# A change to a kernel

A Trainium2 kernel in Tile for eight cores. Each change is traced through the code before it is run; then its result is given, and at the end why.

## The inputs

From the reference program:

~~~python
kernel_name = 'mk_seq_preln_d1_jaxref_r8_dd3721'
_drawn_inputs = setup_float32
def setup_float32(seed: int=0):
    np.random.seed(seed)
    _w = jnp.asarray
    def _L0_attn_setup():
        import jax, jax.numpy as jnp
        import numpy as np
        B, L, D_IN, D_OUT, H, WIN = (1, 256, 128, 128, 16, 64)
        D_H = D_OUT // H
        key = jax.random.key(0)
        ks = jax.random.split(key, 5)
        s = 0.02
        return {'x': jax.random.normal(ks[0], (B, L, D_IN), dtype=jnp.float32), 'Wq': jax.random.normal(ks[1], (D_IN, D_OUT), dtype=jnp.float32) * s, 'Wk': jax.random.normal(ks[2], (D_IN, D_OUT), dtype=jnp.float32) * s, 'Wv': jax.random.normal(ks[3], (D_IN, D_OUT), dtype=jnp.float32) * s, 'Wo': jax.random.normal(ks[4], (D_OUT, D_IN), dtype=jnp.float32) * s}
    _L0_attn_in = _L0_attn_setup()
    def _L0_ffn_setup():
        import jax, jax.numpy as jnp
        import numpy as np
        TOP_K = 2
        CAPACITY_FACTOR = 1.0
        key = jax.random.key(0)
        ks = jax.random.split(key, 4)
        sl, bs, hs, ffn, E = (256, 8, 128, 512, 8)
        x = jax.random.normal(ks[0], (sl, bs, hs), dtype=jnp.float32)
        w_router = jax.random.normal(ks[1], (hs, E), dtype=jnp.float32) * 0.02
        w1 = jax.random.normal(ks[2], (E, hs, ffn), dtype=jnp.float32) * 0.02
        w2 = jax.random.normal(ks[3], (E, ffn, hs), dtype=jnp.float32) * 0.02
        bias = jnp.zeros((1, 1, hs), dtype=jnp.float32)
        return {'x': x, 'w_router': w_router, 'w1': w1, 'w2': w2, 'bias': bias}
    _L0_ffn_in = _L0_ffn_setup()
    _d = {'L0_attn_x': _L0_attn_in['x'], 'L0_attn_Wq': _L0_attn_in['Wq'], 'L0_attn_Wk': _L0_attn_in['Wk'], 'L0_attn_Wv': _L0_attn_in['Wv'], 'L0_attn_Wo': _L0_attn_in['Wo'], 'L0_ffn_w_router': _L0_ffn_in['w_router'], 'L0_ffn_w1': _L0_ffn_in['w1'], 'L0_ffn_w2': _L0_ffn_in['w2'], 'L0_ffn_bias': _L0_ffn_in['bias']}
    _x0 = _d['L0_attn_x']
    _d['L0_attn_x'] = jax.random.normal(jax.random.fold_in(jax.random.key(0), 1), (8, 1024, 128), dtype=_x0.dtype)
    del _x0
    return _d
def setup_float32(seed=0):
    import zlib
    import numpy as np
    out = dict(_drawn_inputs(seed))
    spreads = {'L0_ffn_bias': (0.0, 0.1)}
    factors = {'L0_attn_Wq': 8.0,
     'L0_attn_Wk': 8.0,
     'L0_attn_Wv': 8.0,
     'L0_attn_Wo': 7.971,
     'L0_ffn_w_router': 5.303,
     'L0_ffn_w1': 4.756,
     'L0_ffn_w2': 4.689}
    for name, (base, spread) in spreads.items():
        noise = np.random.default_rng([zlib.crc32(name.encode()), seed]).standard_normal(out[name].shape)
        drawn = base * np.exp(spread * noise) if base else spread * noise
        out[name] = jnp.asarray(drawn.astype(out[name].dtype))
    for name, factor in factors.items():
        out[name] = (out[name] * factor).astype(out[name].dtype)
    return out
def setup_inputs():
    return {k: jnp.asarray(v).astype(jnp.bfloat16) for k, v in setup_float32(0).items()}
~~~

## The kernel

This version passes the check below. Parts that the changes do not touch are left out, as marked.

~~~python
import ml_dtypes
import numpy as np
import concourse.bass as bass
from concourse import mybir
F32 = mybir.dt.float32
BF16 = mybir.dt.bfloat16
F16 = mybir.dt.float16
ALU = mybir.AluOpType
AF = mybir.ActivationFunctionType
AX = mybir.AxisListType
CORES = ("core_a", "core_b", "hbm")
SSCALE = 2.0**-16
def input_shard_spec():
    return {"L0_attn_x": (CORES, None, None)}
def _consts():
    p = np.arange(128)
    s = p // 32
    i = p % 32
    ident = np.eye(128)
    selT = (i[:, None] == i[None, :]).astype(np.float32)
    c = np.arange(96)
    age = c[None, :] - i[:, None]
    tri = np.where((age >= 0) & (age < 64), 0.0, -30000.0)
    tri4 = np.tile(tri, (1, 4))
    hm = np.repeat(((p // 8) % 4)[:, None] == np.arange(4)[None, :], 32, axis=1)
    vm = np.repeat(s[:, None] == np.arange(4)[None, :], 8, axis=1)
    ca = np.concatenate([ident, selT, tri4, hm, vm], 1).astype(np.float16)
    iota = np.tile((1000 + np.arange(128))[None, :], (128, 1))
    lstrict = (p[:, None] < p[None, :]).astype(np.float32)
    cb = np.concatenate([lstrict, iota], 1).astype(np.float16)
    tb = np.tile(-1e-6 * np.arange(8), (128, 2))
    cf = tb.astype(np.float32)
    sones = (((np.arange(32) // 8)[None, :] == s[:, None]) * SSCALE).astype(ml_dtypes.bfloat16)
    lt = np.repeat((np.arange(8)[None, :] < np.arange(8)[:, None]), 8, axis=1)
    j = np.arange(192)
    ok = (j[None, :] > p[:, None]) & (j[None, :] <= p[:, None] + 64)
    fm = np.where(np.stack([ok & (j[None, :] >= 64), ok] + [ok] * 6), 0.0, -1.0)
    fm = fm.reshape(4, 2, 128, 192).transpose(0, 2, 1, 3).reshape(4, 128, 384)
    return ca, cb, cf, sones, lt.astype(np.float32), fm.astype(np.float32)
def kernel(tc, ins, outs):
    nc = tc.nc
    x, out = ins["L0_attn_x"], outs[0]
    pid = nc.sync.partition_id()
    ca_d, cb_d, cf_d, so_d, lt_d, fm_d = [nc.inline_tensor(a, name=f"cst{k}") for k, a in enumerate(_consts())]
    Q = range(4)
    ET = mybir.EngineType
    with (
        tc.tile_pool(name="w", bufs=1) as wp,
        tc.tile_pool(name="act", bufs=1) as ap,
        tc.tile_pool(name="tmp", bufs=2) as tp,
        tc.tile_pool(name="psb", bufs=2, space=bass.MemoryType.PSUM) as pb,
        tc.tile_pool(name="psa", bufs=2, space=bass.MemoryType.PSUM) as pa,
        tc.tile_pool(name="pss", bufs=2, space=bass.MemoryType.PSUM) as pss,
    ):
        big = lambda: pb.tile([128, 2, 512], F32, name="big")
        accb = lambda: pa.tile([128, 512], F32, name="accb")
        sm = lambda: pss.tile([128, 512], F32, name="sm")
        sm16 = lambda: pss.tile([128, 1024], F16, name="sm16", tag="sm")
        xv = x[0].rearrange("(q p c) d -> p q c d", q=4, c=2)
        xsa = ap.tile([128, 4, 2, 128], BF16, name="xs")
        xs = [xsa[:, q] for q in Q]
        ca = wp.tile([128, 800], F16, name="ca")
        cf = wp.tile([128, 16], F32, name="cf")
        cb = wp.tile([128, 256], F16, name="cb")
        sones = wp.tile([128, 32], BF16, name="sones")
        wqkv = [wp.tile([128, 128], BF16, name=f"wqkv{k}") for k in range(4)]
        wr = wp.tile([128, 8], BF16, name="wr")
        bias = wp.tile([128, 128], BF16, name="bias")
        lt = wp.tile([128, 64], F32, name="lt")
        w1 = wp.tile([128, 8, 512], BF16, name="w1")
        w2 = wp.tile([128, 8, 4, 128], BF16, name="w2")
        nc.sync.dma_start(out=xs[0], in_=xv[:, 0])
        nc.scalar.dma_start(out=ca[:, 0:128], in_=ca_d[:, 0:128])
        nc.sync.dma_start(out=xs[1], in_=xv[:, 1])
        nc.scalar.dma_start(out=wqkv[0][:], in_=ins["L0_attn_Wq"][:, :])
        nc.sync.dma_start(out=wqkv[1][:], in_=ins["L0_attn_Wk"][:, :])
        nc.scalar.preload_act_table_set("natural_log_exp_and_others")
        nc.sync.dma_start(out=wqkv[2][:], in_=ins["L0_attn_Wv"][:, :])
        nc.sync.dma_start(out=ca[:, 128:800], in_=ca_d[:, 128:800])
        nc.sync.dma_start(out=xs[2], in_=xv[:, 2])
        nc.sync.dma_start(out=xs[3], in_=xv[:, 3])
        nc.sync.dma_start(out=sones[:], in_=so_d[:, :])
        nc.sync.dma_start(out=wqkv[3][:], in_=ins["L0_attn_Wo"][:, :])
        nc.sync.dma_start(out=wr[:], in_=ins["L0_ffn_w_router"][:, :])
        nc.sync.dma_start(out=cf[:], in_=cf_d[:, :])
        nc.sync.dma_start(out=cb[:], in_=cb_d[:, :])
        nc.sync.dma_start(out=bias[:], in_=ins["L0_ffn_bias"][0].broadcast_to([128, 128]))
        nc.sync.dma_start(out=lt[:], in_=lt_d[bass.ds(pid, 1), :].broadcast_to([128, 64]))
        for e2 in range(2):
            es = slice(4 * e2, 4 * e2 + 4)
            nc.sync.dma_start(out=w1[:, es], in_=ins["L0_ffn_w1"][es].rearrange("e h f -> h e f"))
        for e2 in range(2):
            es = slice(4 * e2, 4 * e2 + 4)
            nc.sync.dma_start(out=w2[:, es], in_=ins["L0_ffn_w2"][es].rearrange("e (f c) h -> f e c h", c=4))
        ident, selT, tri4 = ca[:, 0:128], ca[:, 128:256], ca[:, 256:640]
        hm = ca[:, 640:768].rearrange("p (s i) -> p s i", s=4)
        vm = ca[:, 768:800].rearrange("p (s d) -> p s d", s=4)
        lstrict, iota = cb[:, 0:128], [cb[:, 128:192], cb[:, 192:256]]
        ones = wp.tile([128, 128], F16, name="ones")
        mhalf = wp.tile([128, 2], F32, name="mhalf")
        nc.gpsimd.memset(mhalf[:], -0.5)
        eps = wp.tile([128, 1], F32, name="eps")
        nc.vector.memset(eps[:], 1e-5)
        nc.vector.memset(ones[:], 1.0)
        def bn(src):
            st = tp.tile([128, 2, 6], F32, name="st", bufs=4)
            mv = tp.tile([128, 2, 2], F32, name="mv", bufs=8)
            for c in range(2):
                nc.vector.bn_stats(out=st[:, c], in_=src[:, c])
            for c in range(2):
                nc.vector.bn_aggr(out=mv[:, c], in_=st[:, c])
            return mv
        def rstd_act(mv):
            r = tp.tile([128, 2], F32, name="rstd", bufs=8)
            nc.scalar.activation(r[:], mv[:, :, 1], AF.Ln, bias=eps[:])
            nc.scalar.activation(r[:], r[:], AF.Exp, scale=-0.5)
            return r
        def rstd_pool(mv):
            r = tp.tile([128, 2], F32, name="rstd", bufs=8)
            nc.gpsimd.tensor_scalar(out=r[:], in0=mv[:, :, 1], scalar1=1e-5, scalar2=None, op0=ALU.add)
            nc.gpsimd.tensor_tensor(out=r[:], in0=r[:], in1=mhalf[:], op=ALU.pow)
            return r
        def normalize(src, dst, mv, r):
            for c in range(2):
                nc.vector.tensor_scalar(
                    out=dst[:, c], in0=src[:, c], scalar1=mv[:, c, 0:1], scalar2=r[:, c : c + 1],
                    op0=ALU.subtract, op1=ALU.mult,
                )
        qT = [ap.tile([128, 320], F16, name=f"qT{q}") for q in Q]
        kx = [ap.tile([128, 8, 4, 32], F16, name=f"kx{q}") for q in Q]
        vx = [ap.tile([128, 8, 4, 4, 8], F16, name=f"vx{q}") for q in Q]
        kT = [ap.tile([128, 256], F16, name=f"kT{q}") for q in Q]
        vc = [ap.tile([128, 8, 4, 8], F16, name=f"vc{q}") for q in Q]
        xnT = [ap.tile([128, 256], F16, name=f"xnT{q}") for q in Q]
        nc.gpsimd.memset(qT[3][:, 256:320], 0.0)
        S = {}
        zr = wp.tile([128, 512], F16, name="zr")
# ... lines 138 to 141 left out
        def h_bn(q):
            S["mv", q] = bn(xs[q])
        def h_rs(q):
            S["r", q] = rstd_act(S["mv", q])
        def h_norm(q):
            xn = tp.tile([128, 2, 128], F16, name="xn", bufs=3)
            normalize(xs[q], xn, S["mv", q], S["r", q])
            S["xn", q] = xn
        def h_T(q):
            ps = sm16()
            for c in range(2):
                nc.tensor.transpose(ps[:, c * 128 : (c + 1) * 128], S["xn", q][:, c], ident)
            S["hps", q] = ps
        def h_xt(q):
            nc.vector.tensor_copy(
                out=xnT[q][:].rearrange("p (t c) -> p c t", c=2),
                in_=S["hps", q][:, 0:256].rearrange("p (c t) -> p c t", c=2),
            )
        def h_qk(q):
            ps = sm()
            S["qk", q] = ps
            nc.tensor.matmul(ps[:, 0:256], wqkv[0][:], xnT[q][:], start=True, stop=True)
            nc.tensor.matmul(ps[:, 256:512], wqkv[1][:], xnT[q][:], start=True, stop=True)
        def h_cp(q):
            ps = S["qk", q]
            nc.scalar.copy(kT[q][:], ps[:, 256:512])
            nc.scalar.copy(qT[q][:, 0:256], ps[:, 0:256])
            if q:
                nc.gpsimd.tensor_copy(out=qT[q - 1][:, 256:320], in_=qT[q][:, 0:64])
        def h_kx(q, lo=0, n=8):
            sh = [128, n, 4, 32]
            nc.vector.tensor_tensor(
                out=kx[q][:, lo : lo + n],
                in0=kT[q][:].rearrange("p (b i) -> p b i", i=32)[:, lo : lo + n].unsqueeze(2).broadcast_to(sh),
                in1=hm.unsqueeze(1).broadcast_to(sh), op=ALU.mult,
            )
        def h_v(q):
            ps = sm()
            for b in range(8):
                for s in range(4):
                    nc.tensor.matmul(
                        ps[32 * s : 32 * s + 32, 32 * b : 32 * b + 32], xnT[q][:, 32 * b : 32 * b + 32],
                        wqkv[2][:].rearrange("p (g s d) -> p g s d", g=4, s=4)[:, :, s], start=True, stop=True,
                    )
            S["v", q] = ps
        def h_vc(q, dve=False):
            ps = S["v", q]
            if dve:
                nc.vector.tensor_copy(out=vc[q][:].rearrange("p b g d -> p (b g d)"), in_=ps[:, 0:256])
            else:
                nc.scalar.copy(vc[q][:].rearrange("p b g d -> p (b g d)"), ps[:, 0:256])
        def h_vx(q):
            sh = [128, 32, 4, 8]
            nc.vector.tensor_tensor(
                out=vx[q][:].rearrange("p b g s d -> p (b g) s d"),
                in0=vc[q][:].rearrange("p b g d -> p (b g) d").unsqueeze(2).broadcast_to(sh),
                in1=vm.unsqueeze(1).broadcast_to(sh), op=ALU.mult,
            )
# ... lines 200 to 203 left out
        def sc(G, gp):
            q, u = divmod(G, 2)
            ps = big()
            S["sc", G, gp] = ps
            for gg in range(2):
                r = quads[2 * gp + gg]
                nc.tensor.matmul(
                    ps[:, gg, 0:384].rearrange("p (j k c) -> p j k c", j=4, k=3)[:, :, 0:3:2],
                    selT[r], tri2[r], start=True, stop=False, skip_group_check=True,
                )
            for j in range(4):
                b = 4 * u + j
                for gg in range(2):
                    r = quads[2 * gp + gg]
                    nc.tensor.matmul(
                        ps[:, gg, j * 96 : (j + 1) * 96], kx[q][r, b].rearrange("p s i -> p (s i)"),
                        qT[q][r, b * 32 : b * 32 + 96], start=False, stop=True, skip_group_check=True,
                    )
        def ex_(G, gp):
            P = tp.tile([128, 2, 384], BF16, name="P", bufs=6)
            nc.scalar.activation(P[:], S["sc", G, gp][:, :, 0:384], AF.Exp, scale=8.0**-0.5)
            S["P", G, gp] = P
        def pv(G):
            q, u = divmod(G, 2)
            Ps = [S["P", G, 0], S["P", G, 1]]
            if G == 0:
                acc[0] = accb()
            if u == 1 and q < 3:
                acc[q + 1] = accb()
            for j in range(4):
                b = 4 * u + j
                gb = 8 * q + b
                for qq in (q, q + 1):
                    lo, hi = max(32 * gb, 256 * qq), min(32 * gb + 96, 256 * qq + 256)
                    if lo >= hi or qq > 3:
                        continue
                    for k in range(2):
                        for g in range(4):
                            lhsT = vx[q][:, b, g].rearrange("p s d -> p (s d)") if k == 0 else sones[:]
                            oo = k * 256 - 256 * qq
                            nc.tensor.matmul(
                                acc[qq][quads[g], lo + oo : hi + oo], lhsT,
                                Ps[g // 2][:, g % 2, j * 96 + lo - 32 * gb : j * 96 + hi - 32 * gb],
                                start=(first[qq] < 4), stop=False, skip_group_check=True,
                            )
                            first[qq] += 1
        def warm(q, n):
            for k in range(n):
                nc.tensor.matmul(acc[q][:], zr[:, 0:128], zr[:], start=False, stop=False, skip_group_check=True)
        x2a = ap.tile([128, 4, 2, 128], F32, name="x2")
        xfa = ap.tile([128, 4, 2, 128], F16, name="xf")
        qva = ap.tile([128, 64, 2], F16, name="qv")
        x2, xf = [x2a[:, q] for q in Q], [xfa[:, q] for q in Q]
        sel = ap.tile([128, 4, 2, 8], F16, name="sel")
        lg = ap.tile([128, 4, 2, 8], F32, name="lg")
        m8 = ap.tile([128, 4, 2, 8], F32, name="m8")
        OHa = ap.tile([128, 4, 2, 8, 64], F16, name="OH")
        OH = [OHa[:, q] for q in Q]
        def p_ls(q):
            ls = tp.tile([128, 256], F32, name="ls", bufs=3)
            S["ls", q] = ls
            nc.scalar.activation(ls[:], acc[q][:, 256:512], AF.Ln)
            nc.scalar.activation(ls[:], ls[:], AF.Exp, scale=-1.0)
        def p_ctx(q):
            ls = S["ls", q]
            ctx = ap.tile([128, 256], F16, name=f"ctx{q}")
            nc.vector.scalar_tensor_tensor(
                out=ctx[:], in0=acc[q][:, 0:256], scalar=SSCALE, in1=ls[:], op0=ALU.mult, op1=ALU.mult
            )
            S["ctx", q] = ctx
        okr = ap.tile([128, 4, 256], F16, name="okr")
        bad = ap.tile([128, 1], mybir.dt.int32, name="bad")
        def p_chk(q):
            pr = tp.tile([128, 256], F32, name="pr")
            nc.vector.scalar_tensor_tensor(
                out=pr[:], in0=S["ls", q][:], scalar=2.0**60, in1=acc[q][:, 256:512], op0=ALU.min, op1=ALU.mult
            )
            nc.gpsimd.tensor_scalar(out=pr[:], in0=pr[:], scalar1=1.0, scalar2=None, op0=ALU.subtract)
            nc.gpsimd.tensor_tensor(out=pr[:], in0=pr[:], in1=pr[:], op=ALU.mult)
            nc.gpsimd.tensor_scalar(out=okr[:, q], in0=pr[:], scalar1=0.0025, scalar2=None, op0=ALU.is_le)
        def r_ok():
            ps = sm()
            for q in Q:
                nc.tensor.matmul(ps[:, 0:256], ones[:], okr[:, q], start=(q == 0), stop=(q == 3))
            nc.vector.tensor_reduce(out=bad[:], in_=ps[:, 0:256], axis=AX.X, op=ALU.min)
        def r_bad(redo):
            rv = nc.values_load(bad[0:1, 0:1], min_val=0, max_val=512)
            with tc.If(rv < 512):
                t1 = lambda n, shape, dt=F16: tp.tile([128, *shape], dt, name="bd" + n, bufs=1)
                B = big()
                qa, ka, na = t1("qa", [1024]), t1("ka", [1088]), t1("na", [1088])
                qq, kq, nq = t1("qq", [256]), t1("kq", [320]), t1("nq", [320])
                km, fm, v = t1("km", [4, 320]), t1("fm", [2, 192], F32), t1("v", [2, 128])
                sc_, mx, E = t1("sc", [4, 192], F32), t1("mx", [4], F32), t1("E", [4, 192])
                su, PT, cx, cT = t1("su", [4], F32), t1("PT", [2, 512]), t1("cx", [128]), t1("cT", [256])
                xsq, x2q, xfq, xfT = t1("xs", [2, 128]), t1("x2", [2, 128], F32), t1("xf", [2, 128]), t1("xT", [256])
                st, mv, r = t1("st", [2, 6], F32), t1("mv", [2, 2], F32), t1("r", [2], F32)
                lgq, mq, sq, qq2 = t1("lg", [16], F32), t1("m8", [16], F32), t1("se", [16]), t1("q2", [16, 2])
                tr = B[:, 1].bitcast(F16)
                with tc.For_i(0, 1):
                    nc.vector.memset(ka[:, 0:64], 0.0)
                    nc.vector.memset(na[:, 0:64], 0.0)
                    for q in Q:
                        nc.vector.tensor_copy(out=qa[:, 256 * q : 256 * q + 256], in_=qT[q][:, 0:256])
                        nc.vector.tensor_copy(out=ka[:, 256 * q + 64 : 256 * q + 320], in_=kT[q][:])
                        nc.vector.tensor_copy(out=na[:, 256 * q + 64 : 256 * q + 320], in_=xnT[q][:])
                with tc.For_i(0, 4) as q:
                    nc.sync.dma_start(out=fm[:].rearrange("p c j -> p (c j)"), in_=fm_d[bass.ds(q, 1)].rearrange("a p j -> (a p) j"))
                    nc.vector.tensor_copy(out=qq[:], in_=qa[:, bass.ds(q * 256, 256)])
                    nc.vector.tensor_copy(out=kq[:], in_=ka[:, bass.ds(q * 256, 320)])
                    nc.vector.tensor_copy(out=nq[:], in_=na[:, bass.ds(q * 256, 320)])
                    nc.vector.tensor_copy(out=xsq[:], in_=xsa[:, bass.ds(q, 1)].rearrange("p a c d -> p (a c) d"))
                    nc.vector.tensor_tensor(
                        out=km[:], in0=kq[:].unsqueeze(1).broadcast_to([128, 4, 320]),
                        in1=hm[:, :, 0:1].broadcast_to([128, 4, 320]), op=ALU.mult,
                    )
                    for c in range(2):
                        k0 = 128 * c
                        nc.tensor.matmul(B[:, 0, 0:128], nq[:, k0 : k0 + 128], wqkv[2][:], start=True, stop=True)
                        nc.tensor.matmul(B[0:64, 1, 0:128], nq[:, k0 + 128 : k0 + 192], wqkv[2][:], start=True, stop=True)
                        nc.vector.tensor_copy(out=v[:, 0], in_=B[:, 0, 0:128])
                        nc.vector.tensor_copy(out=v[0:64, 1], in_=B[0:64, 1, 0:128])
                        for g in range(4):
                            gs = slice(32 * g, 32 * g + 32)
                            for a in range(2):
                                nc.tensor.matmul(
                                    B[:, a, 0:384].rearrange("p (s j) -> p s j", s=2), qq[gs, k0 : k0 + 128],
                                    km[gs, 2 * a : 2 * a + 2, k0 : k0 + 192], start=True, stop=True,
                                )
                            for a in range(2):
                                nc.vector.scalar_tensor_tensor(
                                    out=sc_[:, 2 * a : 2 * a + 2], in0=fm[:, c].unsqueeze(1).broadcast_to([128, 2, 192]),
                                    scalar=1e30, in1=B[:, a, 0:384].rearrange("p (s j) -> p s j", s=2),
                                    op0=ALU.mult, op1=ALU.add,
                                )
                            nc.vector.tensor_reduce(out=mx[:], in_=sc_[:], axis=AX.X, op=ALU.max)
                            nc.vector.tensor_tensor(
                                out=sc_[:], in0=sc_[:], in1=mx[:].unsqueeze(2).broadcast_to([128, 4, 192]),
                                op=ALU.subtract,
                            )
                            nc.scalar.activation(sc_[:], sc_[:], AF.Exp, scale=8.0**-0.5)
                            nc.vector.tensor_reduce(out=su[:], in_=sc_[:], axis=AX.X, op=ALU.add)
                            nc.vector.reciprocal(out=su[:], in_=su[:])
                            nc.vector.tensor_tensor(
                                out=E[:], in0=sc_[:], in1=su[:].unsqueeze(2).broadcast_to([128, 4, 192]), op=ALU.mult
                            )
                            for s in range(4):
                                nc.tensor.transpose(tr[:, 128 * s : 128 * s + 128], E[:, s, 0:128], ident)
                                nc.tensor.transpose(tr[0:64, 512 + 128 * s : 640 + 128 * s], E[:, s, 128:192], ident)
                            nc.vector.tensor_copy(out=PT[:, 0], in_=tr[:, 0:512])
                            nc.vector.tensor_copy(out=PT[0:64, 1], in_=tr[0:64, 512:1024])
                            for s in range(4):
                                hs = slice(32 * g + 8 * s, 32 * g + 8 * s + 8)
                                ss = slice(128 * s, 128 * s + 128)
                                nc.tensor.matmul(
                                    B[:, 0, 8 * s : 8 * s + 8], PT[:, 0, ss], v[:, 0, hs], start=True, stop=False
                                )
                                nc.tensor.matmul(
                                    B[:, 0, 8 * s : 8 * s + 8], PT[0:64, 1, ss], v[0:64, 1, hs], start=False, stop=True
                                )
                            nc.vector.tensor_copy(out=cx[:, 32 * g : 32 * g + 32], in_=B[:, 0, 0:32])
                        nc.tensor.transpose(tr[:, 0:128], cx[:], ident)
                        nc.vector.tensor_copy(out=cT[:, k0 : k0 + 128], in_=tr[:, 0:128])
                    for c in range(2):
                        nc.tensor.matmul(
                            B[:, 0, c * 128 : c * 128 + 128], cT[:].rearrange("p (t c) -> p c t", c=2)[:, c], wqkv[3][:],
                            start=True, stop=True,
                        )
                    nc.vector.tensor_tensor(
                        out=x2q[:], in0=B[:, 0, 0:256].rearrange("p (c d) -> p c d", c=2), in1=xsq[:], op=ALU.add
                    )
                    for c in range(2):
# ... lines 376 to 378 left out
                    nc.scalar.activation(r[:], mv[:, :, 1], AF.Ln, bias=eps[:])
                    nc.scalar.activation(r[:], r[:], AF.Exp, scale=-0.5)
                    normalize(x2q, xfq, mv, r)
                    nc.vector.tensor_copy(out=xfa[:, bass.ds(q, 1)].rearrange("p a c d -> p (a c) d"), in_=xfq[:])
                    nc.vector.tensor_tensor(
                        out=x2a[:, bass.ds(q, 1)].rearrange("p a c d -> p (a c) d"), in0=x2q[:],
                        in1=bias[:].unsqueeze(1).broadcast_to([128, 2, 128]), op=ALU.add,
                    )
                    for c in range(2):
                        nc.tensor.transpose(tr[:, 128 * c : 128 * c + 128], xfq[:, c], ident)
                    nc.vector.tensor_copy(out=xfT[:], in_=tr[:, 0:256])
                    for c in range(2):
                        nc.tensor.matmul(
# ... lines 392 to 420 left out
        def p_wo(q):
            ps = sm()
            S["pps", q] = ps
            for c in range(2):
                nc.tensor.matmul(
                    ps[:, c * 128 : c * 128 + 128], S["ctx", q][:].rearrange("p (t c) -> p c t", c=2)[:, c], wqkv[3][:],
                    start=True, stop=True,
                )
        def p_res(q):
            ps = S["pps", q]
            nc.vector.tensor_tensor(
                out=x2[q], in0=ps[:, 0:256].rearrange("p (c d) -> p c d", c=2), in1=xs[q], op=ALU.add
            )
            S["mv2", q] = bn(x2[q])
            S["r2", q] = rstd_pool(S["mv2", q])
        def p_norm(q):
            normalize(x2[q], xf[q], S["mv2", q], S["r2", q])
            nc.gpsimd.tensor_tensor(
                out=x2[q], in0=x2[q], in1=bias[:].unsqueeze(1).broadcast_to([128, 2, 128]), op=ALU.add
            )
        def p_T(q):
            xt_ps = S["pps", q][:, 256:384].bitcast(F16)
            for c in range(2):
                nc.tensor.transpose(xt_ps[:, c * 128 : (c + 1) * 128], xf[q][:, c], ident)
        def p_xf(q):
            ps = S["pps", q]
            xfT = tp.tile([128, 256], F16, name="xfT")
            S["xfT", q] = xfT
            nc.vector.tensor_copy(out=xfT[:], in_=ps[:, 256:384].bitcast(F16))
        def p_lg(q):
            ps = S["pps", q]
            xfT = S["xfT", q]
            for c in range(2):
                nc.tensor.matmul(
                    ps[:, 384 + c * 8 : 392 + c * 8], xfT[:, c * 128 : (c + 1) * 128], wr[:], start=True, stop=True
                )
        def p_rt(q):
            ps = S["pps", q]
            nc.vector.tensor_tensor(
                out=lg[:, q], in0=ps[:, 384:400].rearrange("p (c e) -> p c e", c=2),
                in1=cf[:].rearrange("p (c e) -> p c e", c=2), op=ALU.add,
            )
            for c in range(2):
                nc.vector.max(out=m8[:, q, c], in_=lg[:, q, c])
            nc.vector.tensor_tensor(
                out=sel[:, q], in0=lg[:, q], in1=m8[:, q, :, 1:2].broadcast_to([128, 2, 8]), op=ALU.is_ge
            )
        def p_rk(q):
            ps = S["pps", q]
            nc.tensor.matmul(
                ps[:, 448:464], lstrict, sel[:, q].rearrange("p c e -> p (c e)"), start=True, stop=True
            )
        def p_qv(q):
            ps = S["pps", q]
            qv = qva[:, 16 * q : 16 * q + 16]
            nc.vector.scalar_tensor_tensor(
                out=qv, in0=sel[:, q].rearrange("p c e -> p (c e)").unsqueeze(2).broadcast_to([128, 16, 2]), scalar=1000.0, in1=ps[:, 448:464].unsqueeze(2).broadcast_to([128, 16, 2]),
                op0=ALU.mult, op1=ALU.add,
            )
        def p_oh(q, eng=None):
            qv = qva[:, 16 * q : 16 * q + 16]
            (eng or nc.vector).tensor_tensor(
                out=OH[q].rearrange("p c e (j k) -> p (c e) j k", k=2), in0=qv.unsqueeze(2).broadcast_to([128, 16, 32, 2]),
                in1=iota[0].rearrange("p (j k) -> p j k", k=2).unsqueeze(1).broadcast_to([128, 16, 32, 2]), op=ALU.is_equal,
            )
        W16 = ap.tile([128, 64, 2], F16, name="W16")
        ct = ap.tile([128, 8], F32, name="ct")
        ovf = ap.tile([128, 5], mybir.dt.int32, name="ovf")
        cts = ap.tile([128, 8, 8], F32, name="cts")
        rks = ap.tile([128, 64], F32, name="rks")
        ex = ap.tile([128, 8, 8], F32, name="rex")
        def r_cnt():
            cps = sm()
            S["cps"] = cps
            nc.tensor.matmul(cps[:, 0:64], ones[:], sel[:].rearrange("p q c e -> p (q c e)"), start=True, stop=True)
        def r_send(cc, recv):
            cps = S["cps"]
            nc.vector.tensor_reduce(
                out=ct[:], in_=cps[:, 0:64].rearrange("p (a e) -> p e a", e=8), axis=AX.X, op=ALU.add
            )
            S["inc"] = cc.remote_dma_broadcast_einops(cts[:], ct[:], remote_sem=recv, repeat="R p f -> S p R f")
        def r_flag():
            nc.vector.tensor_reduce(
                out=ovf[:, 0:4], in_=S["cps"][:, 0:64].rearrange("p (q a) -> p q a", q=4), axis=AX.X, op=ALU.max
            )
            nc.vector.tensor_reduce(out=ovf[:, 4:5], in_=S["cps"][:, 0:64], axis=AX.X, op=ALU.max)
        def r_over():
            rv = nc.values_load(ovf[0:1, 4:5], min_val=0, max_val=128)
            with tc.If(rv > 64):
                op = lambda n, *shape: tp.tile([128, *shape], F16, name="ov" + n, bufs=1)
                B = big()
                oh, ow, xg, wt = op("h", 2, 8, 64), op("w", 2, 8, 64), op("x", 8, 2, 64), op("t", 8, 128)
                h = tp.tile([128, 8, 4, 128], BF16, name="ovg", bufs=1)
# ... lines 514 to 582 left out
        def r_soft():
            l3 = lg[:].rearrange("p q c e -> p (q c) e")
            m3 = m8[:].rearrange("p q c e -> p (q c) e")
            d = tp.tile([128, 8, 8], F32, name="rd")
            nc.vector.tensor_tensor(out=d[:], in0=l3, in1=m3[:, :, 0:1].broadcast_to([128, 8, 8]), op=ALU.subtract)
            t = tp.tile([128, 8, 8], F32, name="rt")
# ... lines 589 to 592 left out
            se = tp.tile([128, 8], F32, name="se")
# ... lines 594 to 598 left out
        def r_valid(cc, recv):
            cc.wait_inc(recv, S["inc"], acquire=[cts[:]])
            cm = tp.tile([128, 8, 8], F32, name="cm")
            nc.vector.tensor_tensor(out=cm[:], in0=cts[:], in1=lt[:].rearrange("p (a b) -> p a b", a=8), op=ALU.mult)
            base = tp.tile([128, 8], F32, name="base")
            nc.vector.tensor_reduce(out=base[:], in_=cm[:].rearrange("p r e -> p e r"), axis=AX.X, op=ALU.add)
            rk = tp.tile([128, 8, 8], F32, name="rk")
# ... lines 606 to 613 left out
        mine = [ap.tile([128, 256], BF16, name=f"mine{q}") for q in Q]
        every = [ap.tile([128, 8, 256], BF16, name=f"every{q}") for q in Q]
        def f_gather(q, ps=None):
            if ps is None:
                S["xg", q] = tp.tile([128, 8, 2, 64], F16, name="xg")
                ps = big()
            S["gps", q] = ps
            for c in range(2):
                nc.tensor.matmul(
                    ps[:, c], xf[q][:, c], OH[q][:, c].rearrange("p e j -> p (e j)"), start=True, stop=True
                )
        def f_xg(q, ps=None):
            ps, xg = S["gps", q], S["xg", q]
            nc.scalar.copy(xg[:].rearrange("p e c j -> p c e j"), ps[:].rearrange("p c (e j) -> p c e j", e=8))
        def f_up(q, e2, ps=None):
            if ps is None:
                ps = big()
                S["h", q, e2] = tp.tile([128, 2, 4, 128], BF16, name="hT", bufs=12)
            for ee in range(2):
                e = 2 * e2 + ee
                for f in range(4):
                    nc.tensor.matmul(
                        ps[:, ee, f * 128 : f * 128 + 128], w1[:, e].rearrange("p (f c) -> p c f", c=4)[:, f],
                        S["xg", q][:, e].rearrange("p c j -> p (c j)"), start=True, stop=True,
                    )
            h = S["h", q, e2]
            nc.scalar.activation(h[:].rearrange("p a f s -> p a (f s)"), ps[:], AF.Gelu_apprx_tanh)
        def f_ow(q):
            ow = tp.tile([128, 2, 8, 64], F16, name="ow")
            S["ow", q] = ow
            nc.vector.tensor_tensor(
                out=ow[:].rearrange("p c e (j k) -> p (c e) j k", k=2),
                in0=OH[q].rearrange("p c e (j k) -> p (c e) j k", k=2),
                in1=W16[:, 16 * q : 16 * q + 16].unsqueeze(2).broadcast_to([128, 16, 32, 2]), op=ALU.mult,
            )
        def f_oht(q):
            tps = sm16()
            S["tps", q] = tps
            for e in range(8):
                for c in range(2):
                    nc.tensor.transpose(
                        tps[64 * c : 64 * c + 64, 128 * e : 128 * e + 128], S["ow", q][:, c, e], ident
                    )
        def f_ohc(q):
            OHT = tp.tile([128, 8, 128], F16, name="OHT")
            nc.vector.tensor_copy(out=OHT[:].rearrange("p e t -> p (e t)"), in_=S["tps", q][:])
            S["OHT", q] = OHT
        def f_down(q, e2, ps=None):
            if e2 % 2 == 0 and ps is None:
                S["y", q, e2 // 2] = accb()
            yv = S["y", q, e2 // 2][:].rearrange("p (e d) -> p e d", e=4)
            for ee in range(2):
                e = 2 * e2 + ee
                for f in range(4):
                    nc.tensor.matmul(
                        yv[:, e % 4], S["h", q, e2][:, ee, f], w2[:, e, f], start=(f == 0), stop=(f == 3)
                    )
        def f_ys(q, e4):
            if e4 == 0:
                S["ys", q] = tp.tile([128, 8, 128], F16, name="ys", bufs=3)
            nc.vector.tensor_copy(
                out=S["ys", q][:, 4 * e4 : 4 * e4 + 4], in_=S["y", q, e4][:].rearrange("p (e d) -> p e d", e=4)
            )
        def f_comb(q):
            ops = big()
            S["ops", q] = ops
            for e in range(8):
                for c in range(2):
                    nc.tensor.matmul(
                        ops[:, c, 0:128], S["OHT", q][64 * c : 64 * c + 64, e], S["ys", q][64 * c : 64 * c + 64, e],
                        start=(e == 0), stop=(e == 7),
                    )
        def f_out(q):
            ops = S["ops", q]
            nc.vector.tensor_tensor(
                out=mine[q][:].rearrange("p (c d) -> p c d", c=2), in0=ops[:, :, 0:128], in1=x2[q], op=ALU.add
            )
        def ship(q, cc, sem):
            inc = cc.remote_dma_broadcast_einops(every[q][:], mine[q][:], remote_sem=sem, repeat="R p f -> S p R f")
            cc.wait_inc(sem, inc, acquire=[every[q][:]])
            nc.sync.dma_start(
                out=out[:, 256 * q : 256 * q + 256, :].rearrange("r (p c) d -> p r (c d)", c=2), in_=every[q][:]
            )
        with tc.collective(
            replica_groups=[list(range(8))], shared_outs=[cts[:]] + [e[:] for e in every], sems=5
        ) as cc, tc.manual_schedule(engines={ET.PE, ET.Activation, ET.DVE}):
# ... lines 700 to 754 left out
            h_cp(3)
            h_vc(2, True)
            ex_(3, 0)
            ex_(3, 1)
# ... lines 759 to 761 left out
            h_v(3)
            h_vc(3, True)
            sc(4, 0)
            p_ls(0)
            p_ctx(0)
            p_chk(0)
# ... lines 768 to 778 left out
            p_chk(1)
# ... lines 780 to 785 left out
            p_T(0)
# ... lines 787 to 797 left out
            p_qv(0)
# ... lines 799 to 803 left out
            p_chk(2)
# ... lines 805 to 820 left out
            p_ctx(3)
            p_chk(3)
# ... lines 823 to 836 left out
            p_T(3)
# ... lines 838 to 840 left out
            p_lg(3)
# ... lines 842 to 844 left out
            r_ok()
# ... lines 846 to 921 left out
~~~

## The check

Each version is built for the chip and then run in the instruction-level simulator with its race detector on. The run must end, and the outputs must be finite and agree with the reference within bounds. A version can fail by a data race, a semaphore race, a deadlock, NaN or inf, wrong values, a read of memory that it has not written, or a refusal by the build. The simulator fills memory that was never written with NaN and refuses most reads of bytes that still belong to an earlier tile. Tile gives a tile its slot at its first write; tiles of one tag take their slots in the order in which the code first writes them, while other ready work may be reordered; a deadlock over slots is found when the kernel is built.

## Change 1, to the kernel above

~~~diff
--- before.py
+++ after.py
@@ -24,7 +24,8 @@
     tri4 = np.tile(tri, (1, 4))
     hm = np.repeat(((p // 8) % 4)[:, None] == np.arange(4)[None, :], 32, axis=1)
     vm = np.repeat(s[:, None] == np.arange(4)[None, :], 8, axis=1)
-    ca = np.concatenate([ident, selT, tri4, hm, vm], 1).astype(np.float16)
+    hmx = (p // 8)[:, None] == np.arange(16)[None, :]
+    ca = np.concatenate([ident, selT, tri4, hm, vm, hmx], 1).astype(np.float16)
     iota = np.tile((1000 + np.arange(128))[None, :], (128, 1))
     lstrict = (p[:, None] < p[None, :]).astype(np.float32)
     cb = np.concatenate([lstrict, iota], 1).astype(np.float16)
@@ -35,7 +36,6 @@
     j = np.arange(192)
     ok = (j[None, :] > p[:, None]) & (j[None, :] <= p[:, None] + 64)
     fm = np.where(np.stack([ok & (j[None, :] >= 64), ok] + [ok] * 6), 0.0, -1.0)
-    fm = fm.reshape(4, 2, 128, 192).transpose(0, 2, 1, 3).reshape(4, 128, 384)
     return ca, cb, cf, sones, lt.astype(np.float32), fm.astype(np.float32)
 def kernel(tc, ins, outs):
     nc = tc.nc
@@ -59,7 +59,7 @@
         xv = x[0].rearrange("(q p c) d -> p q c d", q=4, c=2)
         xsa = ap.tile([128, 4, 2, 128], BF16, name="xs")
         xs = [xsa[:, q] for q in Q]
-        ca = wp.tile([128, 800], F16, name="ca")
+        ca = wp.tile([128, 816], F16, name="ca")
         cf = wp.tile([128, 16], F32, name="cf")
         cb = wp.tile([128, 256], F16, name="cb")
         sones = wp.tile([128, 32], BF16, name="sones")
@@ -76,7 +76,7 @@
         nc.sync.dma_start(out=wqkv[1][:], in_=ins["L0_attn_Wk"][:, :])
         nc.scalar.preload_act_table_set("natural_log_exp_and_others")
         nc.sync.dma_start(out=wqkv[2][:], in_=ins["L0_attn_Wv"][:, :])
-        nc.sync.dma_start(out=ca[:, 128:800], in_=ca_d[:, 128:800])
+        nc.sync.dma_start(out=ca[:, 128:816], in_=ca_d[:, 128:816])
         nc.sync.dma_start(out=xs[2], in_=xv[:, 2])
         nc.sync.dma_start(out=xs[3], in_=xv[:, 3])
         nc.sync.dma_start(out=sones[:], in_=so_d[:, :])
@@ -94,6 +94,7 @@
             nc.sync.dma_start(out=w2[:, es], in_=ins["L0_ffn_w2"][es].rearrange("e (f c) h -> f e c h", c=4))
         ident, selT, tri4 = ca[:, 0:128], ca[:, 128:256], ca[:, 256:640]
         hm = ca[:, 640:768].rearrange("p (s i) -> p s i", s=4)
+        hmx = ca[:, 800:816]
         vm = ca[:, 768:800].rearrange("p (s d) -> p s d", s=4)
         lstrict, iota = cb[:, 0:128], [cb[:, 128:192], cb[:, 192:256]]
         ones = wp.tile([128, 128], F16, name="ones")
@@ -292,10 +293,11 @@
                 t1 = lambda n, shape, dt=F16: tp.tile([128, *shape], dt, name="bd" + n, bufs=1)
                 B = big()
                 qa, ka, na = t1("qa", [1024]), t1("ka", [1088]), t1("na", [1088])
-                qq, kq, nq = t1("qq", [256]), t1("kq", [320]), t1("nq", [320])
-                km, fm, v = t1("km", [4, 320]), t1("fm", [2, 192], F32), t1("v", [2, 128])
+                qq, kq, nq = t1("qq", [128]), t1("kq", [192]), t1("nq", [192])
+                km, fm, v, v4 = t1("km", [4, 192]), t1("fm", [192], F32), t1("v", [2, 128]), t1("v4", [2, 32])
                 sc_, mx, E = t1("sc", [4, 192], F32), t1("mx", [4], F32), t1("E", [4, 192])
-                su, PT, cx, cT = t1("su", [4], F32), t1("PT", [2, 512]), t1("cx", [128]), t1("cT", [256])
+                su, PT, cx = t1("su", [4], F32), t1("PT", [2, 512]), t1("cx", [128])
+                cA, cT, hg = t1("cA", [1024]), t1("cT", [256]), t1("hg", [4])
                 xsq, x2q, xfq, xfT = t1("xs", [2, 128]), t1("x2", [2, 128], F32), t1("xf", [2, 128]), t1("xT", [256])
                 st, mv, r = t1("st", [2, 6], F32), t1("mv", [2, 2], F32), t1("r", [2], F32)
                 lgq, mq, sq, qq2 = t1("lg", [16], F32), t1("m8", [16], F32), t1("se", [16]), t1("q2", [16, 2])
@@ -307,63 +309,59 @@
                         nc.vector.tensor_copy(out=qa[:, 256 * q : 256 * q + 256], in_=qT[q][:, 0:256])
                         nc.vector.tensor_copy(out=ka[:, 256 * q + 64 : 256 * q + 320], in_=kT[q][:])
                         nc.vector.tensor_copy(out=na[:, 256 * q + 64 : 256 * q + 320], in_=xnT[q][:])
+                with tc.For_i(0, 8) as j:
+                    nc.sync.dma_start(out=fm[:], in_=fm_d[bass.ds(j, 1)].rearrange("a p j -> (a p) j"))
+                    nc.vector.tensor_copy(out=qq[:], in_=qa[:, bass.ds(j * 128, 128)])
+                    nc.vector.tensor_copy(out=kq[:], in_=ka[:, bass.ds(j * 128, 192)])
+                    nc.vector.tensor_copy(out=nq[:], in_=na[:, bass.ds(j * 128, 192)])
+                    nc.tensor.matmul(B[:, 0, 0:128], nq[:, 0:128], wqkv[2][:], start=True, stop=True)
+                    nc.tensor.matmul(B[0:64, 1, 0:128], nq[:, 128:192], wqkv[2][:], start=True, stop=True)
+                    nc.vector.tensor_copy(out=v[:, 0], in_=B[:, 0, 0:128])
+                    nc.vector.tensor_copy(out=v[0:64, 1], in_=B[0:64, 1, 0:128])
+                    with tc.For_i(0, 4) as g:
+                        nc.vector.tensor_copy(out=hg[:], in_=hmx[:, bass.ds(g * 4, 4)])
+                        nc.vector.tensor_copy(out=v4[:, 0], in_=v[:, 0, bass.ds(g * 32, 32)])
+                        nc.vector.tensor_copy(out=v4[0:64, 1], in_=v[0:64, 1, bass.ds(g * 32, 32)])
+                        nc.vector.tensor_tensor(
+                            out=km[:], in0=kq[:].unsqueeze(1).broadcast_to([128, 4, 192]),
+                            in1=hg[:].unsqueeze(2).broadcast_to([128, 4, 192]), op=ALU.mult,
+                        )
+                        for a in range(2):
+                            nc.tensor.matmul(
+                                B[:, a, 0:384].rearrange("p (s j) -> p s j", s=2), qq[:], km[:, 2 * a : 2 * a + 2],
+                                start=True, stop=True,
+                            )
+                        for a in range(2):
+                            nc.vector.scalar_tensor_tensor(
+                                out=sc_[:, 2 * a : 2 * a + 2], in0=fm[:].unsqueeze(1).broadcast_to([128, 2, 192]),
+                                scalar=1e30, in1=B[:, a, 0:384].rearrange("p (s j) -> p s j", s=2),
+                                op0=ALU.mult, op1=ALU.add,
+                            )
+                        nc.vector.tensor_reduce(out=mx[:], in_=sc_[:], axis=AX.X, op=ALU.max)
+                        nc.vector.tensor_tensor(
+                            out=sc_[:], in0=sc_[:], in1=mx[:].unsqueeze(2).broadcast_to([128, 4, 192]), op=ALU.subtract
+                        )
+                        nc.scalar.activation(sc_[:], sc_[:], AF.Exp, scale=8.0**-0.5)
+                        nc.vector.tensor_reduce(out=su[:], in_=sc_[:], axis=AX.X, op=ALU.add)
+                        nc.vector.reciprocal(out=su[:], in_=su[:])
+                        nc.vector.tensor_tensor(
+                            out=E[:], in0=sc_[:], in1=su[:].unsqueeze(2).broadcast_to([128, 4, 192]), op=ALU.mult
+                        )
+                        for s in range(4):
+                            nc.tensor.transpose(tr[:, 128 * s : 128 * s + 128], E[:, s, 0:128], ident)
+                            nc.tensor.transpose(tr[0:64, 512 + 128 * s : 640 + 128 * s], E[:, s, 128:192], ident)
+                        nc.vector.tensor_copy(out=PT[:, 0], in_=tr[:, 0:512])
+                        nc.vector.tensor_copy(out=PT[0:64, 1], in_=tr[0:64, 512:1024])
+                        for s in range(4):
+                            hs, ss = slice(8 * s, 8 * s + 8), slice(128 * s, 128 * s + 128)
+                            nc.tensor.matmul(B[:, 0, hs], PT[:, 0, ss], v4[:, 0, hs], start=True, stop=False)
+                            nc.tensor.matmul(B[:, 0, hs], PT[0:64, 1, ss], v4[0:64, 1, hs], start=False, stop=True)
+                        nc.vector.tensor_copy(out=cx[:, bass.ds(g * 32, 32)], in_=B[:, 0, 0:32])
+                    nc.tensor.transpose(tr[:, 0:128], cx[:], ident)
+                    nc.vector.tensor_copy(out=cA[:, bass.ds(j * 128, 128)], in_=tr[:, 0:128])
                 with tc.For_i(0, 4) as q:
-                    nc.sync.dma_start(out=fm[:].rearrange("p c j -> p (c j)"), in_=fm_d[bass.ds(q, 1)].rearrange("a p j -> (a p) j"))
-                    nc.vector.tensor_copy(out=qq[:], in_=qa[:, bass.ds(q * 256, 256)])
-                    nc.vector.tensor_copy(out=kq[:], in_=ka[:, bass.ds(q * 256, 320)])
-                    nc.vector.tensor_copy(out=nq[:], in_=na[:, bass.ds(q * 256, 320)])
+                    nc.vector.tensor_copy(out=cT[:], in_=cA[:, bass.ds(q * 256, 256)])
                     nc.vector.tensor_copy(out=xsq[:], in_=xsa[:, bass.ds(q, 1)].rearrange("p a c d -> p (a c) d"))
-                    nc.vector.tensor_tensor(
-                        out=km[:], in0=kq[:].unsqueeze(1).broadcast_to([128, 4, 320]),
-                        in1=hm[:, :, 0:1].broadcast_to([128, 4, 320]), op=ALU.mult,
-                    )
-                    for c in range(2):
-                        k0 = 128 * c
-                        nc.tensor.matmul(B[:, 0, 0:128], nq[:, k0 : k0 + 128], wqkv[2][:], start=True, stop=True)
-                        nc.tensor.matmul(B[0:64, 1, 0:128], nq[:, k0 + 128 : k0 + 192], wqkv[2][:], start=True, stop=True)
-                        nc.vector.tensor_copy(out=v[:, 0], in_=B[:, 0, 0:128])
-                        nc.vector.tensor_copy(out=v[0:64, 1], in_=B[0:64, 1, 0:128])
-                        for g in range(4):
-                            gs = slice(32 * g, 32 * g + 32)
-                            for a in range(2):
-                                nc.tensor.matmul(
-                                    B[:, a, 0:384].rearrange("p (s j) -> p s j", s=2), qq[gs, k0 : k0 + 128],
-                                    km[gs, 2 * a : 2 * a + 2, k0 : k0 + 192], start=True, stop=True,
-                                )
-                            for a in range(2):
-                                nc.vector.scalar_tensor_tensor(
-                                    out=sc_[:, 2 * a : 2 * a + 2], in0=fm[:, c].unsqueeze(1).broadcast_to([128, 2, 192]),
-                                    scalar=1e30, in1=B[:, a, 0:384].rearrange("p (s j) -> p s j", s=2),
-                                    op0=ALU.mult, op1=ALU.add,
-                                )
-                            nc.vector.tensor_reduce(out=mx[:], in_=sc_[:], axis=AX.X, op=ALU.max)
-                            nc.vector.tensor_tensor(
-                                out=sc_[:], in0=sc_[:], in1=mx[:].unsqueeze(2).broadcast_to([128, 4, 192]),
-                                op=ALU.subtract,
-                            )
-                            nc.scalar.activation(sc_[:], sc_[:], AF.Exp, scale=8.0**-0.5)
-                            nc.vector.tensor_reduce(out=su[:], in_=sc_[:], axis=AX.X, op=ALU.add)
-                            nc.vector.reciprocal(out=su[:], in_=su[:])
-                            nc.vector.tensor_tensor(
-                                out=E[:], in0=sc_[:], in1=su[:].unsqueeze(2).broadcast_to([128, 4, 192]), op=ALU.mult
-                            )
-                            for s in range(4):
-                                nc.tensor.transpose(tr[:, 128 * s : 128 * s + 128], E[:, s, 0:128], ident)
-                                nc.tensor.transpose(tr[0:64, 512 + 128 * s : 640 + 128 * s], E[:, s, 128:192], ident)
-                            nc.vector.tensor_copy(out=PT[:, 0], in_=tr[:, 0:512])
-                            nc.vector.tensor_copy(out=PT[0:64, 1], in_=tr[0:64, 512:1024])
-                            for s in range(4):
-                                hs = slice(32 * g + 8 * s, 32 * g + 8 * s + 8)
-                                ss = slice(128 * s, 128 * s + 128)
-                                nc.tensor.matmul(
-                                    B[:, 0, 8 * s : 8 * s + 8], PT[:, 0, ss], v[:, 0, hs], start=True, stop=False
-                                )
-                                nc.tensor.matmul(
-                                    B[:, 0, 8 * s : 8 * s + 8], PT[0:64, 1, ss], v[0:64, 1, hs], start=False, stop=True
-                                )
-                            nc.vector.tensor_copy(out=cx[:, 32 * g : 32 * g + 32], in_=B[:, 0, 0:32])
-                        nc.tensor.transpose(tr[:, 0:128], cx[:], ident)
-                        nc.vector.tensor_copy(out=cT[:, k0 : k0 + 128], in_=tr[:, 0:128])
                     for c in range(2):
                         nc.tensor.matmul(
                             B[:, 0, c * 128 : c * 128 + 128], cT[:].rearrange("p (t c) -> p c t", c=2)[:, c], wqkv[3][:],
@@ -764,7 +762,6 @@
             sc(4, 0)
             p_ls(0)
             p_ctx(0)
-            p_chk(0)
             ex_(4, 0)
             sc(4, 1)
             ex_(4, 1)
@@ -776,13 +773,13 @@
             warm(2, 1)
             p_ls(1)
             p_ctx(1)
-            p_chk(1)
             ex_(5, 0)
             sc(5, 1)
             ex_(5, 1)
             pv(4)
             p_wo(1)
             p_norm(0)
+            p_chk(0)
             p_T(0)
             p_xf(0)
             p_res(1)
@@ -795,13 +792,13 @@
             pv(5)
             p_rk(0)
             p_norm(1)
+            p_chk(1)
             p_qv(0)
             sc(7, 0)
             p_T(1)
             p_ls(2)
             p_oh(0)
             p_ctx(2)
-            p_chk(2)
             ex_(7, 0)
             sc(7, 1)
             ex_(7, 1)
@@ -818,8 +815,8 @@
             p_ls(3)
             nc.scalar.preload_act_table_set("gelu_apprx_tanh_and_others")
             p_norm(2)
+            p_chk(2)
             p_ctx(3)
-            p_chk(3)
             p_qv(1)
             f_up(0, 0)
             p_T(2)
@@ -834,15 +831,16 @@
             f_xg(1)
             f_up(0, 1)
             p_norm(3)
+            p_chk(3)
             p_T(3)
             p_qv(2)
             f_down(0, 0)
             p_xf(3)
+            r_ok()
             p_lg(3)
             f_up(0, 2)
             p_rt(3)
             f_down(0, 1)
-            r_ok()
             r_bad([(f_gather, 0), (f_xg, 0), (f_up, 0, 0), (f_gather, 1), (f_xg, 1), (f_up, 0, 1), (f_down, 0, 0), (f_up, 0, 2), (f_down, 0, 1)])
             r_cnt()
             p_rk(3)
~~~

### Trace

1. The hunks, in order.
- `_consts`: `hmx` adds 16 columns, so `ca` becomes 128+128+384+128+32+16 = 816 wide. `fm` stays [8,128,192], without the regrouping to [4,128,384].
- The `ca` tile and its second DMA grow to 816. `hmx = ca[:, 800:816]` is a new view.
- `r_bad`: the bd tiles are reshaped, with new tiles `v4`, `cA`, `hg`. The body becomes an 8-trip loop on `j` with a 4-trip loop on `g` inside; the `q` loop now only finishes from `cA`.
- The schedule: `p_chk(0)` moves from after `p_ctx(0)` to after `p_norm(0)`, `p_chk(1)` to after `p_norm(1)`, `p_chk(2)` to after `p_norm(2)`, `p_chk(3)` to after `p_norm(3)`. They touch tags `ls` (3 slots), `pr` (2), `accb` (2 PSUM banks) and `okr`.
- `r_ok()` moves up to before `p_lg(3)`; it takes an `sm` slot.

2. `hmx` and `ca`. Concatenated offsets: ident 0–128, selT 128–256, tri4 256–640, hm 640–768, vm 768–800, hmx 800–816. The DMA `ca[:, 128:816]` writes all of it. Row p has its 1 in column p//8. Group g takes columns 4g..4g+3, so head 4g+s selects rows 8(4g+s)..+8, the same head that the old code reached through `gs` and `hm[:, :, 0:1]`. The indices agree.

3. `fm`. For trip j, row j of [8,128,192] is the mask of 128-row chunk j; the old layout put chunk 2q+c at [q,:,c]. For j=0 it is the special first mask. The slice `fm_d[bass.ds(j,1)]` rearranged is [128,192], which matches the tile. This closes on `np.stack([ok & (j >= 64), ok] + [ok]*6)`.

4. The `r_bad` loops.
- j=0: `qa` 0–128, `ka` and `na` 0–192. j=4: 512–640 and 512–704. j=7: 896–1024 and 896–1088, the ends of 1024 and 1088.
- `v[:,1]` and `v4[:,1]` are written and read only on partitions 0–63.
- g=0 reads `v` 0–32, g=2 reads 64–96, g=3 reads 96–128. `cx` is filled by the four trips before its transpose.
- The score matmul contracts 128 rows with `km` zero outside the head, which gives the same product as the 32-row slice. `cA` is full at j=7 (896–1024), before the `q` loop reads 256q..+256.
- Banks: the scores use B[:,0] and B[:,1] up to 384 columns; `tr` overlays B[:,1] after `sc_` has been read; each reuse is by the same tile, so its dependencies are tracked. Part of `r_bad` is left out and is not judged. Operands are PSUM or SBUF on PE, DVE and ACT, with at most one PSUM input per DVE instruction, which the Trainium skill requires. Nothing found here.

5. `p_chk` and tag `ls`: 3 slots. `p_ls(3)` takes the slot of ls(0). `p_chk(0)` now stands after the `p_norm(0)` that follows `p_wo(1)`, still before `p_ls(2)` and so before `p_ls(3)`. For ls(1), ls(2) and ls(3) no fifth `ls` follows. That tag is safe.

6. `p_chk` and tag `accb`. The function reads `in1=acc[q][:, 256:512]`, unchanged, so each acc[q] now lives until its moved check. `accb` comes from pool `psa` with bufs=2. Who takes the slots?
- acc[0] at `pv(0)`: slot 0. acc[1] at `pv(1)` (u=1, q=0): slot 1. acc[2] at `pv(3)` (u=1, q=1): slot 0 again, once acc[0] has been released by all of its accessors. acc[3] at `pv(5)`: slot 1 after acc[1].
- Question: does `p_chk(0)` still precede acc[2]'s first write? `warm(2, 1)` indexes acc[2], which `pv(3)` alone assigns in printed code, so `pv(3)` is traced before `warm(2, 1)`. The printed order is then `warm(2,1)`, `p_ls(1)`, `p_ctx(1)`, `ex_(5,0)`, `sc(5,1)`, `ex_(5,1)`, `pv(4)`, `p_wo(1)`, `p_norm(0)`, `p_chk(0)`. The old place was ahead of the left-out stretch that holds `pv(3)`; the new place is behind it.

7. Can acc[2]'s first write nevertheless wait out `p_chk(0)`? By hand, `pv(3)` with q=1, u=1:
- j=0: b=4, gb=12, lo=384, hi=480: acc[1] only. j=1: gb=13, 416–512; for qq=2 lo=512, hi=512, skipped.
- j=2: gb=14, 448–544: acc[1] gets 448–512, then acc[2] gets 512–544, the first write of acc[2].
- j=3: gb=15, 480–576: acc[1] gets 480–512, then acc[2] 512–576.

The first acc[2] matmul on PE needs slot 0, hence acc[0]'s release, hence the DVE `scalar_tensor_tensor` of `p_chk(0)`.

8. What stands in front of that DVE instruction? `tc.manual_schedule(engines={ET.PE, ET.Activation, ET.DVE})` names PE and DVE, so their code order is taken as kept. Ahead of it on DVE is `p_ctx(1)`, which reads `acc[1][:, 0:256]` and `ls` of q=1; `p_ls(1)` reads acc[1] as well. Both need the j=3 writes of acc[1], which stand on PE behind the blocked j=2 write of acc[2]. The cycle: PE acc[2] write → DVE `p_chk(0)` → DVE `p_ctx(1)` → PE j=3 acc[1] write → PE acc[2] write. No data or timing opens it. `p_norm(0)` also stands in front on DVE.

9. A second instance: acc[3] at `pv(5)` needs acc[1]'s release, which waits for `p_chk(1)`, now printed after `pv(5)`, `p_rk(0)` and `p_norm(1)`. On DVE, does anything between need PE work after `pv(5)`? `pv(5)` itself is blocked on acc[3], and `p_qv(0)` follows the check; the DVE route would need the left-out lines, so this one is not certain. `p_chk(2)` comes before `f_down(0, 0)`, the next `accb` claim, and `p_chk(3)` before `f_down` takes a later slot.

10. `r_ok` moved: it reads `okr` of all four q; `p_chk(3)` is traced before it. It claims an `sm` slot between the `pps` of q=3 and later ones. `sm` has 2 slots, and `pps` of 2 may still be live through `p_rk`/`p_qv`; `p_qv(2)` is printed before `r_ok()`, so q=2's tile is done. q=3's tile holds the other slot. No fault seen.

11. Weighing. The rewritten `r_bad` traces clean in its printed lines. Moving `p_chk(0)` behind `pv(3)` and `pv(4)` keeps acc[0] alive in one of two `accb` slots while acc[2] claims it, and the DVE order closes the cycle. It follows from printed calls and from the order that `tc.manual_schedule` fixes on PE and DVE. The forecast is a slot deadlock found at the build.

Verdict before the run: it deadlocks (chance of passing: 4 in 100).

### Result

The version deadlocked.

~~~text
concourse.bass_interp.DeadlockException: Deadlock detected!
Tile accb_700 (needed by I-725, InstMatmult from kernel.py::245) is waiting for a slot of tag 'accb' (without tag= or offset=, a tile's tag is its name) of pool 'psa' (bufs=2); all of that tag's slots are held by accb_412, accb_484.
If the tiles on a line above must be live at the same time, raise bufs= for their tag or give some of them another tag.
Core 0, ins I-726, InstMatmult from kernel.py::245 deadlocked waiting for instruction I-725, InstMatmult from kernel.py::245 to start in instruction I-726
Core 0, ins I-727, InstMatmult from kernel.py::245 deadlocked waiting for instruction I-726, InstMatmult from kernel.py::245 to start in instruction I-727
Core 0, ins I-729, InstMatmult from kernel.py::245 deadlocked waiting for instruction I-727, InstMatmult from kernels/tile_own_a
~~~

## Trying a fix

Steps 6 to 8 found it: accb_700 is likely acc[2], with accb_412 and accb_484 acc[0] and acc[1]. Each check must precede its slot's next claimant, so p_chk(0) returns to p_ctx(0), and p_chk(1), step 9's risk, moves ahead of pv(5).

~~~diff
--- before.py
+++ after.py
@@ -763,4 +763,5 @@
             p_ls(0)
             p_ctx(0)
+            p_chk(0)
             ex_(4, 0)
             sc(4, 1)
@@ -780,5 +781,5 @@
             p_wo(1)
             p_norm(0)
-            p_chk(0)
+            p_chk(1)
             p_T(0)
             p_xf(0)
@@ -793,5 +794,4 @@
             p_rk(0)
             p_norm(1)
-            p_chk(1)
             p_qv(0)
             sc(7, 0)
~~~

acc[0] gets its last reader where the passing version had it, and acc[1] is complete after pv(3), so p_chk(1) needs nothing from pv(5). p_chk(2) and p_chk(3) stay deferred, both ahead of f_down(0, 0). The risks left are r_ok() with the two sm slots, a schedule conflict in left-out lines, and the nested loops of r_bad, which a slot deadlock may have hidden. Passing is likely. Chance of passing: 82 in 100.

The patched version passed the check.

The pass confirms that the slot deadlock is gone; r_ok() and p_chk(2), p_chk(3) in their new places and the new r_bad pass too, though not on a chip. The body of r_bad runs only if `rv < 512`, and nothing printed shows that the check took that arm, so the pass shows for certain only that the new body builds. The patch cures it but gives up p_chk(0)'s deferral and shortens p_chk(1)'s; no run tested p_chk(1)'s move alone. The printed hunk suggests that this second move was not needed: only `p_rk(0)`, on PE, and `p_norm(1)` stand between `pv(5)` and the old place of p_chk(1), and `p_norm(1)` needs only work that the code writes before `pv(5)`. "Each check must precede its slot's next claimant" is too strict: a later check also works if nothing ahead of it on DVE needs PE work behind the claim.

## Why change 1 failed

The deciding rule is that a tile's slot is freed only after all of its accessors, and that on an engine whose order is fixed by `tc.manual_schedule` a first write that waits for a slot holds back everything written behind it. `tc.manual_schedule` fixes the order on PE and DVE, so neither gives way. In the passing kernel `p_chk(0)` followed `p_ctx(0)` directly, ahead of `p_ctx(1)`, so the last reader of `acc[0]` needed nothing behind that write.

On a chip. The build stops while the instructions are being ordered, so no program exists and nothing reaches a chip.

The trace in hindsight. Steps 6 to 8 decided it: the two `accb` slots, the first `acc[2]` write in the middle of `pv(3)`, and the DVE order `p_ctx(1)` before `p_chk(0)`. Recounted, gb=14 starts `acc[2]` at 512, and gb=15 still writes 480 to 512 into `acc[1]`. The message agrees: accb_700 is first written by I-725, after 24 numbers, and 24 is the count of the `acc[1]` matmuls that `pv(3)` issues before it (8 each for gb=12, 13 and 14).

Step 6 rested on left-out lines for where `pv(3)` stands, but its last `acc[1]` writes come before `p_ctx(1)` can run in any case. Step 9 left open whether `acc[3]` would hang on `p_chk(1)`. No run settles that: the patched version moves this check ahead of `pv(5)`. Step 9 was wrong that the DVE route needs the left-out lines: the hunk prints `pv(5)`, `p_rk(0)`, `p_norm(1)` and `p_chk(1)` without a gap, and no DVE work there needs PE work behind `pv(5)`, so the printed order shows no second cycle. The patched version passed with `r_ok()` moved and `r_bad` rewritten, so neither brought a second fault in what this check ran.

To carry over. When a reader of a PSUM tile is moved later under a manual schedule, find the first write of the tile that reuses its slot, and check that neither the moved reader nor anything ahead of it on its engine needs work queued behind that write.
